# A change to a kernel

A Trainium2 kernel in raw Bass. Each change is traced through the code before it is run; then its result is given, and at the end why.

## The inputs

From the reference program:

~~~python
kernel_name = 'mk_seq_preln_d1_jaxref_r8_d210f3'
~~~

The reference program's inputs, by name, type and shape:

~~~text
L0_attn_hidden_states: float32 [8, 256, 256]
L0_attn_freqs_cis: float32 [256, 32]
L0_attn_Wq: float32 [256, 3072]
L0_attn_Wkv_a: float32 [256, 128]
L0_attn_kv_gamma: float32 [64]
L0_attn_kv_beta: float32 [64]
L0_attn_Wkv_b: float32 [64, 4096]
L0_attn_Wout: float32 [2048, 256]
L0_ffn_gate_w: float32 [256, 8]
L0_ffn_w_gate: float32 [8, 256, 176]
L0_ffn_w_up: float32 [8, 256, 176]
L0_ffn_w_down: float32 [8, 176, 256]
L0_ffn_sw_gate: float32 [256, 352]
L0_ffn_sw_up: float32 [256, 352]
L0_ffn_sw_down: float32 [352, 256]
~~~

## The kernel

This version passes the check below. Parts that the changes do not touch are left out, as marked.

~~~python
from contextlib import ExitStack
import concourse.bass as bass
from concourse import mybir
F32 = mybir.dt.float32
F32R = mybir.dt.float32r
I32 = mybir.dt.int32
ALU = mybir.AluOpType
ACT = mybir.ActivationFunctionType
AX = mybir.AxisListType
P = 128
B, S, D = 8, 256, 256
NT = S // P
KD = D // P
NH, DN, DR, DV, RANK = 16, 128, 64, 128, 64
DQK = DN + DR
NP = NH // 2
HR = DR // 2
PAIRS = B * NP
HEADS = B * NH
E, H = 8, 176
# ... lines 21 to 31 left out
ROOM = B * S
TILES = TOP * B * S // P + E - 1
ROWS = E * ROOM + P
WIDE = D + 2
TOKENS = B * S
FIRST = 4
def chunk_rows(m):
    return min(P, HS - m * P)
def flat2(t):
    return t[:, :, :].rearrange("p a b -> p (a b)")
def tile(j):
    return slice(j * P, (j + 1) * P)
class Events:
    def __init__(self, nc, ctx):
        def sem(name):
            return ctx.enter_context(nc.semaphore(name))
        self.in_loaded = [sem(f"in_loaded{b}") for b in range(B)]
        self.xf_stored = sem("xf_stored")
        self.scattered = [sem(f"scattered{n}") for n in range(2)]
# ... lines 51 to 58 stand in the diff
            sem, ("vara_done", "rsa_part", "rsa_done", "xha_done", "xa_turned", "xahi_done", "xalo_done"))
        self.kv_full, self.vark_done, self.rsk_part, self.rsk_done, self.kr_done, self.kn_done, self.kp_part, self.kp_done = map(
            sem, ("kv_full", "vark_done", "rsk_part", "rsk_done", "kr_done", "kn_done", "kp_part", "kp_done"))
        self.k_turned, self.khi_done, self.klo_done, self.kvhi_done, self.kvlo_done = map(
            sem, ("k_turned", "khi_done", "klo_done", "kvhi_done", "kvlo_done"))
        self.x2_done, self.varf_done, self.rsf_part, self.rsf_done, self.xhf_done, self.xf_turned, self.xfhi_done, self.xflo_done = map(
            sem, ("x2_done", "varf_done", "rsf_part", "rsf_done", "xhf_done", "xf_turned", "xfhi_done", "xflo_done"))
        self.logits_full, self.lmax_done, self.gate_exp_done, self.masks_done, self.rank_full, self.slots_done = map(
            sem, ("logits_full", "lmax_done", "gate_exp_done", "masks_done", "rank_full", "slots_done"))
        self.table_done = sem("table_done")
        self.tags_done, self.to_done, self.cleared = map(sem, ("tags_done", "to_done", "cleared"))
        self.gu_full, self.silu_done, self.unit_done, self.uhi_done, self.ulo_done, self.down_done, self.acc_done = map(
            sem, ("gu_full", "silu_done", "unit_done", "uhi_done", "ulo_done", "down_done", "acc_done"))
        self.xg_loaded = [sem(f"xg_loaded{n}") for n in range(4)]
        self.y_stored = [sem(f"y_stored{n}") for n in range(3)]
        self.xt_full, self.xthi_done, self.xtlo_done, self.g_full, self.act_done, self.u_done = map(
            sem, ("xt_full", "xthi_done", "xtlo_done", "g_full", "act_done", "u_done"))
        self.ut_full, self.uthi_done, self.utlo_done, self.y_full, self.y_done = map(
            sem, ("ut_full", "uthi_done", "utlo_done", "y_full", "y_done"))
        self.gathered = [sem(f"gathered{b}") for b in range(B)]
        self.fin_done = sem("fin_done")
        self.zeros_set, self.ones_set = sem("zeros_set"), sem("ones_set")
        self.part_in = [sem(f"part_in{n}") for n in range(PARTS + DOWNS)]
        self.part_hi, self.part_lo = sem("part_hi"), sem("part_lo")
        self.dve_step = sem("dve_step")
PARTS = 3 + 4 * KD
DOWNS = E // 2
class Layer:
    def __init__(self, nc, ctx):
        def sb(name, shape, dt=F32):
            return ctx.enter_context(nc.sbuf_tensor(name, shape, dt))
        def bank(name):
            return ctx.enter_context(nc.psum_tensor(name, [P, 2, S], F32))
# ... lines 92 to 94 left out
        with ExitStack() as early:
            self.wq_hi, self.wq_lo = (early.enter_context(nc.sbuf_tensor(f"wq_{x}", [P, KD, NH, P], F32R)) for x in ("hi", "lo"))
# ... lines 97 to 115 left out
        self.ident = sb("ident", [P, P])
        self.before = sb("before", [P, P], F32R)
        self.ones = sb("ones", [P, P], F32R)
        self.qcos = sb("qcos", [P, S])
        self.qsin = sb("qsin", [P, S])
# ... lines 121 to 148 left out
        self.xa = [sb(f"xa{n}", [P, 2, KD, S], F32R) for n in range(2)]
        self.xa_hi, self.xa_lo = ([t[:, n, :, :] for t in self.xa] for n in range(2))
        self.kT_hi, self.kT_lo = ([sb(f"kT_{x}{n}", [P, S], F32R) for n in range(2)] for x in ("hi", "lo"))
# ... lines 152 to 156 left out
        self.ps_o = bank("ps_o")
# ... lines 158 to 164 left out
def products(nc):
    def three(out, pairs, start=True, stop=True, skip=False):
        last = None
        terms = [t for sh, sl, mh, ml in pairs for t in ((sh, mh), (sh, ml), (sl, mh))]
        for n, (stat, mov) in enumerate(terms):
            last = nc.tensor.matmul(out, stat, mov, start=start and n == 0, stop=stop and n == len(terms) - 1,
                                    skip_group_check=skip)
        return last
    return three
def prepare_pe(nc, L, pe):
    ev, three = L.events, products(nc)
    def prep_turn(b):
# ... lines 177 to 181 left out
        for k in range(KD):
            for j in range(NT):
                last = nc.tensor.transpose(L.xa_spot(b)[:, k, tile(j)], L.xhat_a[:, j, tile(k)], L.ident[:, :])
        last.then_inc(ev.xa_turned, 1)
    def prep_kv(b):
        xa_hi, xa_lo = L.xa_hi[b % 2], L.xa_lo[b % 2]
        pe.wait_ge(ev.xalo_done, b + 1)
        for j in range(NT):
            last = three(L.kv_spot(b)[:, tile(j)],
# ... lines 191 to 193 left out
    def prep_k(b):
        pe.wait_ge(ev.kp_done, b + 1)
        for j in range(NT):
            last = nc.tensor.transpose(L.k_spot(b)[:, tile(j)], L.kp[:, j, :], L.ident[:, :])
        last.then_inc(ev.k_turned, 1)
    return prep_turn, prep_kv, prep_k
def prepare_act(nc, L, act):
    ev = L.events
    copy = lambda out, src: nc.scalar.activation(out, src, ACT.Copy)
    def prep_normal(b):
# ... lines 204 to 206 left out
        for j in range(NT):
            last = nc.scalar.activation(L.xhat_a[:, j, :], L.x2[:, b, j, :], ACT.Identity, scale=L.rstd_a[:, j:j + 1], bias=L.off_a[:, j:j + 1])
        last.then_inc(ev.xha_done, 1)
    def prep_x(b):
# ... lines 211 to 213 left out
        copy(L.xa_hi[b % 2], L.xa_spot(b)[:, :, :]).then_inc(ev.xahi_done, 1)
    def prep_k(b):
        act.wait_ge(ev.k_turned, b + 1)
        if b >= 2:
            act.wait_ge(ev.s_full, NH * (b - 1))
        copy(L.kT_hi[b % 2][:, :], L.k_spot(b)).then_inc(ev.khi_done, 1)
    return prep_normal, prep_x, prep_k
def chains(nc, L, dve):
    vec, bn = nc.vector, L.bn
# ... lines 223 to 230 left out
    def moments(src, mean, var, done):
        for j in range(NT):
            last = vec.bn_stats(bn[:, j, :], src(j))
        step(last, carry=True)
# ... lines 235 to 237 left out
        vec.tensor_scalar(mean[:, :, 0], mean[:, :, 0], -1.0, None, ALU.mult)
        vec.tensor_scalar(var[:, :], mean[:, :, 1], EPS, None, ALU.add).then_inc(done, 1)
    return step, moments, minus_hi
def prepare_dve(nc, L, dve):
    ev, vec = L.events, nc.vector
# ... lines 243 to 257 left out
    def prep_rot(b):
# ... lines 259 to 263 left out
        for n, (x, trig) in enumerate(((evens, L.kcos), (odds, L.ksin), (evens, L.ksin), (odds, L.kcos))):
            last = vec.tensor_tensor(krot[:, n, :, :], x, trig[:, :, :], ALU.mult)
        last.then_inc(ev.kr_done, 1)
    def prep_kn(b):
# ... lines 268 to 271 left out
        for j in range(NT):
            last = vec.tensor_scalar(kp[:, j, 0:RANK], L.kv_spot(b)[:, j * P:j * P + RANK], L.rstd_k[:, j:j + 1], L.off_k[:, j:j + 1],
                                     ALU.mult, ALU.add)
# ... lines 275 to 279 left out
def rounding(nc, L):
    gp, one = nc.gpsimd, L.one
    def hi_of(hi, src):
        ones = one[0:src.shape[0], 0:1]
        while ones.ndim < src.ndim:
            ones = ones.unsqueeze(1)
        return gp.tensor_tensor(hi, src, ones.to_broadcast(list(src.shape)), ALU.mult)
    return hi_of
def prepare_pool(nc, L, pool):
    ev, gp, hi_of = L.events, nc.gpsimd, rounding(nc, L)
    kp, krot = L.kp, L.krot
    def power(var, mean, rstd, off, ready, free, part, done, b):
# ... lines 292 to 296 left out
        gp.tensor_tensor(off[:, :], mean[:, :, 0], rstd[:, :], ALU.mult).then_inc(done, 1)
# ... lines 298 to 301 left out
    def prep_kp(b):
# ... lines 303 to 309 left out
        wide = lambda t: t[:, :].unsqueeze(1).to_broadcast([P, NT, RANK])
        gp.tensor_tensor(lat, lat, wide(L.gamma), ALU.mult).then_inc(ev.kp_part, 1)
        pool.wait_ge(ev.kp_part, b + 1)
        gp.tensor_tensor(lat, lat, wide(L.beta), ALU.add).then_inc(ev.kp_done, 1)
    def prep_latents(b):
        pool.wait_ge(ev.kp_done, b + 1)
        if b >= 2:
            pool.wait_ge(ev.pv_done, NH * (b - 1))
# ... lines 318 to 322 left out
def expert_parts(L, d):
    def part(which, src, *at, form=lambda t: t):
        hi, lo, raw = (t[at] for t in which)
# ... lines 326 to 332 left out
    def shared_down(rows, at, to):
        return part((L.sd_hi, L.sd_lo, L.sd_raw), d["sw_down"][at * P:at * P + (to - at - 1) * P + rows, :].rearrange("(c p) n -> p c n", p=rows),
                    slice(0, rows), slice(at, to), slice(0, D))
# ... lines 336 to 362 left out
class Front:
    def __init__(self, nc, L, sb, sem):
# ... lines 365 to 372 left out
        self.theta_in, self.small_in, self.scales_in = map(sem, ("theta_in", "small_in", "scales_in"))
        self.heads_in = [sem(f"heads_in{g}") for g in range(NH // GROUP)]
        self.ident_step, self.const_step, self.rope_hi, self.rope_lo = map(sem, ("ident_step", "const_step", "rope_hi", "rope_lo"))
        self.w_turned, self.w_evac, self.w_full, self.whi_done, self.wlo_done = map(sem, ("w_turned", "w_evac", "w_full", "whi_done", "wlo_done"))
        self.angle_step, self.angle_done, self.cos_angle, self.sin_done, self.cos_done, self.trig_turned, self.trig_set, self.small_hi = map(
            sem, ("angle_step", "angle_done", "cos_angle", "sin_done", "cos_done", "trig_turned", "trig_set", "small_hi"))
        self.made = L.ps_o, L.ps_y
# ... lines 380 to 388 left out
def front_sp(nc, L, F, d, sp):
    ev = L.events
    def load_x(b):
        sp.dma_start(L.x2[:, b, :, :], d["x"][b, :, :].rearrange("(j p) m -> p j m", p=P)).then_inc(ev.in_loaded[b], 16)
    def load_heads(g):
# ... lines 394 to 397 left out
        sp.dma_start(L.wkvb_raw[g % RING][:, :, :], d["Wkv_b"].rearrange("c (h n) -> c h n", h=NH)[:, heads, :]).then_inc(F.heads_in[g], 16)
        for k in range(KD):
            sp.dma_start(L.wq_raw[g % RING][:, k, :, :],
                         d["Wq"].rearrange("(k p) (h n) -> p k h n", p=P, h=NH)[:, k, heads, :]).then_inc(F.heads_in[g], 16)
# ... lines 402 to 406 left out
    for g in range(2, NH // GROUP):
# ... lines 408 to 413 left out
def front_act(nc, L, F, d, act, beside):
# ... lines 415 to 423 left out
    def trig():
        wide = lambda t: t[:, :, :].unsqueeze(2).to_broadcast([P, NT, 4, HR])
# ... lines 426 to 437 left out
    for h in range(NH):
        if h + 1 < NH:
# ... lines 440 to 450 left out
def front_pe(nc, L, F, pe, beside):
    pe.wait_ge(F.ident_step, 2)
    for n in range(40):
        nc.tensor.transpose(L.ps_t[0][:, 0, 0:P], L.ident[:, :], L.ident[:, :])
    def trig():
        pe.wait_ge(F.sin_done, 1)
        pe.wait_ge(F.cos_done, 1)
        for n, t in enumerate((F.cos4, F.sin4)):
            for j in range(NT):
                last = nc.tensor.transpose((L.ps_q, L.ps_m)[n][:, 0, tile(j)], t[:, j, :, :].rearrange("p r f -> p (r f)"), L.ident[:, :])
        last.then_inc(F.trig_turned, 1)
    def turn(h):
# ... lines 463 to 468 left out
        for k in range(KD):
            nc.tensor.transpose(to[:, tile(k)], L.wq_raw[g % RING][:, k, h % GROUP, 0:DN], L.ident[:, :])
        at = KD * P
        for part in (0, DN, DN):
            last = nc.tensor.transpose(to[:, at:at + RANK], L.wkvb_raw[g % RING][:, h % GROUP, part:part + DN], L.ident[0:RANK, 0:RANK])
            at += RANK
        last.then_inc(F.w_turned, 1)
    def multiply(h):
        pe.wait_ge(F.w_evac, h + 1)
        if h >= 2:
            pe.wait_ge(F.wlo_done, h - 1)
# ... lines 480 to 486 left out
    for h in range(NH):
        if h + 1 < NH:
# ... lines 489 to 491 left out
def front_dve(nc, L, F, dve, beside, clear):
    vec, ev = nc.vector, L.events
# ... lines 494 to 496 left out
    vec.memset(L.second[:, :], float(S))
# ... lines 498 to 504 left out
        last = vec.tensor_copy(L.kv_lo[n][:, :, 0:3:2, :], zeros)
# ... lines 506 to 516 left out
    step(vec.tensor_scalar(tu, th, 1.0 / two_pi, to_round, ALU.mult, ALU.add))
    step(vec.tensor_scalar(tu, tu, -to_round, None, ALU.add))
    step(vec.scalar_tensor_tensor(an, tu, -first, th, ALU.mult, ALU.add))
    step(vec.scalar_tensor_tensor(an, tu, -second, an, ALU.mult, ALU.add))
    step(vec.scalar_tensor_tensor(an, tu, -(two_pi - first - second), an, ALU.mult, ALU.add))
    vec.tensor_scalar(an, an, 3.1415925, -3.1415925, ALU.min, ALU.max).then_inc(F.angle_done, 1)
    dve.wait_ge(F.angle_done, 1)
    step(vec.scalar_tensor_tensor(tu, an, -1.0, an, ALU.mult, ALU.min))
# ... lines 525 to 531 left out
    at = E + ROOM // P
    for to in (L.tile_no, L.row_no, L.spare_row, L.token):
        vec.tensor_copy(to[:, :], F.counts_i[:, at:at + to.shape[1]])
        at += to.shape[1]
# ... lines 536 to 539 left out
    def trig():
        dve.wait_ge(F.trig_turned, 1)
        even, odd = slice(RANK, RANK + HR), slice(RANK + HR, RANK + DR)
        vec.tensor_scalar(L.qcos[RANK:P, :], L.ps_q[RANK:P, 0, :], SCALE, None, ALU.mult)
        vec.tensor_scalar(L.qsin[even, :], L.ps_m[even, 0, :], -SCALE, None, ALU.mult)
        vec.tensor_scalar(L.qsin[odd, :], L.ps_m[odd, 0, :], SCALE, None, ALU.mult).then_inc(F.trig_set, 1)
# ... lines 546 to 548 left out
    for h in range(NH):
# ... lines 550 to 554 left out
        vec.tensor_tensor(L.wo_lo[rows, h // 2, :], prod[rows, KD * RANK:KD * RANK + D],
                          L.wo_hi[rows, h // 2, :].bitcast(F32), ALU.subtract).then_inc(F.wlo_done, 1)
# ... lines 557 to 565 left out
def front_pool(nc, L, F, pool, beside):
    gp, ev = nc.gpsimd, L.events
    gp.memset(L.ident[:, :], 0.0).then_inc(F.ident_step, 1)
    pool.wait_ge(F.ident_step, 1)
    gp.affine_select(out=L.ident[:, :], in_=L.ident[:, :], compare_op=ALU.not_equal, fill=1.0, base=0,
# ... lines 571 to 574 left out
    at = 0
    for count, stride, base, down in ((E, ROOM, 0, 0), (ROOM // P, P, 0, 0), (TILES, 1, 0, 0), (1, 1, 0, 1), (TILES, P, TOP * TOKENS, 1),
                                      (NT, P, 0, 1)):
        gp.iota(F.counts_i[:, at:at + count], [[stride, count]], base=base, channel_multiplier=down).then_inc(F.const_step, 1)
        at += count
# ... lines 580 to 585 left out
    for g in range(NH // GROUP):
# ... lines 587 to 591 left out
def loop(nc, L, d):
    ev = L.events
    with ExitStack() as ctx:
# ... lines 595 to 598 left out
        xfs = nc.dram_tensor("normal_turned", (B, P, 2 * KD * S), F32, kind="Internal").ap()
        xhat_f, xhat_g = (sb(f"xhat_{x}", [P, NT, WIDE]) for x in "fg")
        xhat_of = [xhat_f, xhat_g] * (B // 2)
        xf = sb("xf", [P, 2, KD, S], F32R)
# ... lines 603 to 605 left out
        nmax = sb("nmax", [P, NH, NT])
        rsum = sb("rsum", [P, NH, NT])
# ... lines 608 to 613 left out
        rest1 = sb("rest1", [P, NT, 2 * E])
        rest2 = sb("rest2", [P, NT, 2 * E])
        both = sb("both", [P, NT, E], F32R)
        choice = sb("choice", [P, TOP, NT, E])
        where = sb("where", [P, NT, E])
        row_f = sb("row_f", [P, TOP, NT])
        with ExitStack() as attending:
            def at(name, shape, dt=F32):
                return attending.enter_context(nc.sbuf_tensor(name, shape, dt))
            qswap = [at(f"qswap{n}", [P, 2, S]) for n in range(2)]
            qf = [at(f"qf{n}", [P, 2, S]) for n in range(2)]
            q_hi, q_lo = ([at(f"q_{x}{n}", [P, 2, S], F32R) for n in range(2)] for x in ("hi", "lo"))
            probs = [at(f"probs{n}", [P, NT, S]) for n in range(3)]
            with ExitStack() as early:
                F = Front(nc, L, lambda name, shape, dt=F32: early.enter_context(nc.sbuf_tensor(name, shape, dt)),
# ... lines 629 to 636 stand in the diff
        u_hi, u_lo = ([sb(f"u_{x}{n}", [P, S], F32R) for n in range(3)] for x in ("hi", "lo"))
        act_g, u_g = ([sb(f"{name}{n}", [P, H]) for n in range(2)] for name in ("act_g", "u_g"))
        xg = [sb(f"xg{n}", [P, WIDE]) for n in range(4)]
        xt_hi, xt_lo = ([sb(f"xt_{x}{n}", [P, KD, P], F32R) for n in range(3)] for x in ("hi", "lo"))
        ut_hi, ut_lo = ([sb(f"ut_{x}{n}", [P, HC, P], F32R) for n in range(2)] for x in ("hi", "lo"))
        yb = [sb(f"yb{n}", [P, D]) for n in range(3)]
        passed, part = (sb(name, [P, TILES, E]) for name in ("passed", "part"))
        over = sb("over", [P, E, ROOM // P])
        counts = sb("counts", [P, E])
        n_tiles = sb("n_tiles", [P, E])
        last_tile = sb("last_tile", [P, E])
        jump = sb("jump", [P, E])
        expert_f, begun, taken, first_f, low, high, row_of, left_out = (sb(name, [P, TILES]) for name in (
            "expert_f", "begun", "taken", "first_f", "low", "high", "row_of", "left_out"))
        expert_i, row0_i = (sb(name, [1, TILES], I32) for name in ("expert_i", "row0_i"))
# ... lines 652 to 656 left out
        by_parts = dict(n=2, k=KD, s=S)
# ... lines 658 to 662 left out
        ps_x, ps_g, ps_u, ps_e = (L.ps_m, L.ps_q), (L.ps_o, L.ps_y), L.ps_t, L.ps_s
# ... lines 664 to 667 left out
        three = products(nc)
# ... lines 669 to 671 left out
        part_round.update({PAIRS - 3 + n: PARTS + n for n in range(3)})
        def batch(b):
            return 0 <= b < B
        def pair(g):
            return 0 <= g < PAIRS
        block = ctx.enter_context(nc.Block())
        @block.sync
        def _(sp):
# ... lines 680 to 683 left out
            def load_turned(b):
                if b < 2:
                    sp.wait_ge(ev.q_full, PAIRS - NP * (1 - b))
                elif b < 6:
                    sp.wait_ge(ev.out_done, PAIRS)
# ... lines 689 to 704 left out
            def clear():
                sp.wait_ge(ev.zeros_set, 3)
                sp.dma_start(xs[:, :].rearrange("(e n) m -> n e m", n=P)[:, 0:E * ROOM // P + 1:ROOM // P, :],
                             xhat_g[:, 0:1, :].to_broadcast([P, E + 1, WIDE])).then_inc(ev.cleared, 16)
            def gather(b):
                sp.dma_start(got[b][:, :, :, :].rearrange("p k j m -> p (k j) m"),
                             ys[b * TOP * S:(b + 1) * TOP * S, :].rearrange("(n p) m -> p n m", p=P)).then_inc(ev.gathered[b], 16)
            front_sp(nc, L, F, d, sp)
            clear()
            for g in range(PAIRS + NP):
                i, r = divmod(g, NP)
                if r == 7 and batch(i - 1):
                    store_turned(i - 1)
                if g == PAIRS - 7:
                    load_turned(0)
                if g == PAIRS - 4:
# ... lines 721 to 723 left out
                if g == PAIRS:
# ... lines 725 to 741 left out
        def _(pe):
            prep_turn, prep_kv, prep_k = prepare_pe(nc, L, pe)
            def query(g):
                i, p = divmod(g, NP)
                if p == 0:
                    pe.wait_ge(ev.xalo_done, i + 1)
                if i == 0:
                    pe.wait_ge(F.wlo_done, 2 * p + 2)
# ... lines 750 to 753 left out
                for n in range(2):
                    h = 2 * p + n
                    last = three(L.ps_q[:, n, :],
                                 [(L.wq_hi[:, k, h, :], L.wq_lo[:, k, h, :], xa_hi[:, k, :], xa_lo[:, k, :]) for k in range(KD)])
                last.then_inc(ev.q_full, 1)
            def scores(h):
                g, n = divmod(h, 2)
                i = g // NP
                pe.wait_ge(ev.qlo_done, g + 1)
                if g % NP == 0 and n == 0:
                    pe.wait_ge(ev.klo_done, i + 1)
                if h >= 2:
                    pe.wait_ge(ev.exp_done, h - 1)
                for j in range(NT):
                    last = three(L.ps_s[h % 2][:, j, :],
# ... lines 769 to 775 stand in the diff
                    for j in range(NT):
                        last = nc.tensor.transpose(turned[h % 2][:, c, tile(j)], probs[h % 3][:, j, tile(c)], L.ident[:, :])
                last.then_inc(ev.t_full, 1)
            def attend(h):
# ... lines 780 to 787 stand in the diff
                wide = "p n c -> p (n c)"
                last = three(L.ps_o[:, 0, :],
# ... lines 790 to 804 stand in the diff
                if p == 0 and i >= 1:
                    pe.wait_ge(ev.x2_done, i)
                for j in range(NT):
                    last = three(L.ps_y[:, j, :], [(o_hi[g % 2][:, tile(j)], o_lo[g % 2][:, tile(j)], L.wo_hi[:, p, :], L.wo_lo[:, p, :])],
                                 start=p == 0 and j == 0, stop=p == NP - 1, skip=True)
                last.then_inc(ev.out_done, 1)
            def turn_f(b):
                pe.wait_ge(ev.xhf_done, b + 1)
                if b + 2 < B:
                    pe.wait_ge(ev.klo_done, b + 3)
                else:
                    pe.wait_ge(ev.slots_done, b)
                for k in range(KD):
                    for j in range(NT):
                        last = nc.tensor.transpose(misc[:, k, tile(j)], xhat_of[b][:, j, tile(k)], L.ident[:, :])
                last.then_inc(ev.xf_turned, 1)
            def logits(b):
                pe.wait_ge(ev.xflo_done, b + 1)
                for j in range(NT):
                    last = three(misc[:, 0, j * E:(j + 1) * E],
                                 [(xf_hi[:, k, tile(j)], xf_lo[:, k, tile(j)], L.gw_hi[:, k, :], L.gw_lo[:, k, :]) for k in range(KD)])
                last.then_inc(ev.logits_full, 1)
            def rank(b):
                pe.wait_ge(ev.masks_done, b + 1)
                for n, (terms, at) in enumerate((([(L.before, 0)], 0), ([(L.ones, 0), (L.before, 1)], 1), ([(L.ones, 0), (L.ones, 1)], 2))):
                    for m, (stat, j) in enumerate(terms):
                        last = nc.tensor.matmul(misc[:, 0, at * E:(at + 1) * E], stat[:, :], both[:, j, :], start=m == 0, stop=m == len(terms) - 1)
                last.then_inc(ev.rank_full, 1)
            def gate_up(b, m):
# ... lines 834 to 836 left out
                if n == 0:
                    pe.wait_ge(ev.qcos_done, PAIRS)
                    pe.wait_ge(ev.part_lo, splits_upto(L, 2))
                elif n == 1:
                    pe.wait_ge(ev.exp_done, HEADS)
# ... lines 842 to 845 left out
                for g in range(2):
                    last = three(gu_spot(n)[0:rows, g, :],
# ... lines 848 to 850 left out
            def down(b, m):
                n = ES * b + m
                pe.wait_ge(ev.ulo_done, n + 1)
                if n == 0:
                    pe.wait_ge(ev.exp_done, HEADS)
# ... lines 856 to 858 left out
                for j in range(NT):
                    last = three(ps_d[b % 2][:, j, :], [(u_hi[n % 3][0:rows, tile(j)], u_lo[n % 3][0:rows, tile(j)],
# ... lines 861 to 863 left out
            def rows_turn(j):
# ... lines 865 to 867 left out
                for k in range(KD):
                    last = nc.tensor.transpose(ps_x[j % 2][:, 0, tile(k)], xg[j % 4][:, tile(k)], L.ident[:, :])
                last.then_inc(ev.xt_full, 1)
            experts = {}
            def rows_gate_up(j):
# ... lines 873 to 879 left out
                last = three(flat2(ps_g[j % 2])[:, 0:2 * H], [(xt_hi[j % 3][:, k, :], xt_lo[j % 3][:, k, :], *mgu[k]) for k in range(KD)])
                last.then_inc(ev.g_full, 1)
            def units_turn(j):
# ... lines 883 to 887 left out
                for c in range(HC):
                    last = nc.tensor.transpose(ps_u[j % 2][0:HK, 0, tile(c)], u_g[j % 2][:, c * HK:(c + 1) * HK], L.ident[:, :])
                last.then_inc(ev.ut_full, 1)
            def rows_down(j):
# ... lines 892 to 897 left out
                three(ps_e[j % 2][:, 0, :], [(ut_hi[j % 2][0:HK, c, :], ut_lo[j % 2][0:HK, c, :], *md[c]) for c in range(HC)]
# ... lines 899 to 911 left out
            for g in range(PAIRS):
                i, r = divmod(g, NP)
                if pair(g + 1):
                    scores(2 * (g + 1))
                if pair(g - 1):
                    turn(2 * (g - 1) + 1)
                if r == 1 and batch(i - 2):
                    rank(i - 2)
                if r == 2 and batch(i + 1):
                    prep_turn(i + 1)
                if r == 3 and batch(i + 1):
                    prep_kv(i + 1)
                if r == 5 and batch(i + 1):
                    prep_k(i + 1)
                if routed(i, r) == 6 and batch(i - 1):
                    turn_f(i - 1)
                if routed(i, r) == 7 and batch(i - 1):
                    logits(i - 1)
                if pair(g + 4):
# ... lines 931 to 938 stand in the diff
                    project(g - 3)
                turn(2 * g)
                if pair(g - 1):
                    attend(2 * (g - 1))
                    attend(2 * (g - 1) + 1)
# ... lines 944 to 950 stand in the diff
            gate_up(0, 2)
            gate_up(1, 0)
            project(PAIRS - 1)
            down(0, 0)
            gate_up(1, 1)
            rank(B - 2)
            down(0, 1)
            gate_up(1, 2)
            down(0, 2)
            turn_f(B - 1)
            gate_up(2, 0)
            logits(B - 1)
            down(1, 0)
            gate_up(2, 1)
# ... lines 965 to 991 left out
            for n in range(ES * FIRST, ES * B + 2):
                if n <= last:
# ... lines 994 to 997 left out
                    gate_up(*divmod(n, ES))
                if n >= ES * FIRST + 2:
                    down(*divmod(n - 2, ES))
        @block.scalar
        def _(act):
            copy = lambda out, src: nc.scalar.activation(out, src, ACT.Copy)
            prep_normal, prep_x, prep_k = prepare_act(nc, L, act)
            split_hi = part_hi(nc, L, act)
            def swap(g):
# ... lines 1007 to 1009 left out
                copy(qswap[g % 2][even, :, :], L.ps_q[odd, :, :])
                copy(qswap[g % 2][odd, :, :], L.ps_q[even, :, :]).then_inc(ev.qraw_done, 1)
            def query_hi(g):
                act.wait_ge(ev.qrot_done, g + 1)
                if g >= 2:
                    act.wait_ge(ev.s_full, 2 * g - 2)
                copy(q_hi[g % 2][:, :, :], qf[g % 2][:, :, :]).then_inc(ev.qhi_done, 1)
            def exps(h):
                act.wait_ge(ev.max_done, h + 1)
                if h >= 3:
                    act.wait_ge(ev.t_full, h - 2)
                for j in range(NT):
                    last = nc.scalar.activation(probs[h % 3][:, j, :], L.ps_s[h % 2][:, j, :], ACT.Exp,
                                                bias=nmax[:, h % NH, j:j + 1], accum_out=rsum[:, h % NH, j:j + 1])
                last.then_inc(ev.exp_done, 1)
            def probs_hi(h):
                act.wait_ge(ev.t_full, h + 1)
# ... lines 1027 to 1037 stand in the diff
                    act.wait_ge(ev.out_done, g - 1)
                copy(o_hi[g % 2][:, :], on[g % 2][:, :]).then_inc(ev.ohi_done, 1)
            def normal_f(b):
                act.wait_ge(ev.rsf_done, b + 1)
                if b == 1:
                    act.wait_ge(ev.cleared, 16)
                if b >= 2:
                    act.wait_ge(ev.scattered[b % 2], 64 * (b // 2))
                    act.wait_ge(ev.xf_turned, b - 1)
                for j in range(NT):
                    last = nc.scalar.activation(xhat_of[b][:, j, 0:D], L.x2[:, b, j, :], ACT.Identity, scale=rstd_f[:, j:j + 1], bias=off_f[:, j:j + 1])
                last.then_inc(ev.xhf_done, 1)
            def turned_hi(b):
                act.wait_ge(ev.xf_turned, b + 1)
                if b >= 1:
                    act.wait_ge(ev.xf_stored, 16 * b)
                    act.wait_ge(ev.logits_full, b)
                copy(xf_hi, misc[:, :, :]).then_inc(ev.xfhi_done, 1)
# ... lines 1056 to 1068 left out
            def unit_hi(b, m):
# ... lines 1070 to 1074 left out
                copy(u_hi[n % 3][0:rows, :], unit[n % 2][0:rows, :]).then_inc(ev.uhi_done, 1)
            def rows_hi(j):
# ... lines 1077 to 1079 left out
                copy(xt_hi[j % 3][:, :, :].rearrange("p k n -> p (k n)"), ps_x[j % 2][:, 0, :]).then_inc(ev.xthi_done, 1)
# ... lines 1081 to 1085 left out
            def units_hi(j):
# ... lines 1087 to 1089 left out
                copy(ut_hi[j % 2][0:HK, :, :].rearrange("p c n -> p (c n)"), ps_u[j % 2][0:HK, 0, :]).then_inc(ev.uthi_done, 1)
            def rows_out(j):
# ... lines 1092 to 1094 left out
                copy(yb[j % 3][:, :], ps_e[j % 2][:, 0, :]).then_inc(ev.y_done, 1)
            def beside(h):
                if h == 2:
                    prep_normal(0)
                if h == 3:
                    prep_x(0)
                if h in (6, 9, 12, 15):
                    swap(h // 3 - 2)
                if h in (10, 12):
                    query_hi(h // 2 - 5)
                if h == 10:
                    prep_k(0)
                if h == 14:
                    exps(0)
            front_act(nc, L, F, d, act, beside)
# ... lines 1110 to 1115 stand in the diff
                    probs_hi(2 * (g - 1) + 1)
                if pair(g - 2):
# ... lines 1118 to 1125 stand in the diff
                    prep_normal(i + 1)
                if g in part_round:
                    split_hi(part_round[g])
                if r == 2 and batch(i + 1):
                    prep_x(i + 1)
                if r == 5 and batch(i + 1):
                    prep_k(i + 1)
                if routed(i, r) == 6 and batch(i - 1):
                    turned_hi(i - 1)
                if routed(i, r) == 7 and batch(i - 1):
                    gate_exp(i - 1)
# ... lines 1137 to 1146 stand in the diff
            unit_hi(0, 1)
            silu(0, 2)
            silu(1, 0)
            unit_hi(0, 2)
            silu(1, 1)
            split_hi(PARTS + 3)
            normal_f(B - 1)
            unit_hi(1, 0)
            silu(1, 2)
            turned_hi(B - 1)
            unit_hi(1, 1)
            nc.scalar.activation(L.warm[:, :], L.one[:, :], ACT.Exp)
            gate_exp(B - 1)
            silu(2, 0)
            unit_hi(1, 2)
            silu(2, 1)
            unit_hi(2, 0)
            for n in range(2 * ES + 1, FIRST * ES - 2):
                silu(*divmod(n + 1, ES))
                unit_hi(*divmod(n, ES))
# ... lines 1167 to 1185 left out
        def _(dve):
            vec = nc.vector
            step, moments, minus_hi = chains(nc, L, dve)
            prep_moments, prep_x, prep_kv, prep_rot, prep_kn, prep_k = prepare_dve(nc, L, dve)
            split_lo = part_lo(nc, L, dve)
            def query_cos(g):
                dve.wait_ge(ev.qraw_done, g + 1)
                if g >= 2:
                    dve.wait_ge(ev.qlo_done, g - 1)
                vec.tensor_tensor(qf[g % 2][:, :, :], L.ps_q[:, :, :], L.qcos[:, :].unsqueeze(1).to_broadcast([P, 2, S]),
                                  ALU.mult).then_inc(ev.qcos_done, 1)
            def maxima(h):
                dve.wait_ge(ev.s_full, h + 1)
                vec.tensor_reduce(nmax[:, h % NH, :], L.ps_s[h % 2][:, :, :], AX.X, ALU.max, negate=True).then_inc(ev.max_done, 1)
            def inverse(g):
# ... lines 1201 to 1224 stand in the diff
            def moments_f(b):
                dve.wait_ge(ev.x2_done, b + 1)
                if b >= 1:
                    dve.wait_ge(ev.rsf_done, b)
                moments(lambda j: L.x2[:, b, j, :], mean_f, var_f, ev.varf_done)
            def turned_lo(b):
                dve.wait_ge(ev.xfhi_done, b + 1)
                minus_hi(xf_lo, misc[:, :, :], xf_hi).then_inc(ev.xflo_done, 1)
            def gate_max(b):
                dve.wait_ge(ev.logits_full, b + 1)
                vec.tensor_reduce(lmax[:, :], misc[:, 0, 0:NT * E].rearrange("p (j e) -> p j e", j=NT), AX.X, ALU.max,
                                  negate=True).then_inc(ev.lmax_done, 1)
            def masks(b):
                dve.wait_ge(ev.gate_exp_done, b + 1)
                step(vec.reciprocal(einv[:, :], esum[:, :]))
                step(vec.tensor_tensor(score[:, :, 0:E], eprob[:, :, :], einv[:, :].unsqueeze(2).to_broadcast([P, NT, E]), ALU.mult), carry=True)
# ... lines 1241 to 1244 left out
                step(vec.tensor_tensor(L.weight[:, b, :, TOP:E], L.weight[:, b, :, TOP:E],
                                       L.sentinel[:, 0:E - TOP].unsqueeze(1).to_broadcast([P, NT, E - TOP]), ALU.min), carry=True)
# ... lines 1247 to 1253 left out
            def places(b):
                dve.wait_ge(ev.rank_full, b + 1)
                got_rank = misc[:, 0, 0:3 * E].rearrange("p (n e) -> p n e", n=3)
                step(vec.tensor_tensor(where[:, :, :], got_rank[:, 0:NT, :], L.base[:, :].unsqueeze(1).to_broadcast([P, NT, E]), ALU.add))
                vec.tensor_tensor(L.base[:, :], got_rank[:, NT, :], L.base[:, :], ALU.add)
                dve.wait_ge(ev.masks_done, b + 1)
                for k in range(TOP):
                    last = vec.tensor_tensor(choice[:, k, :, :], choice[:, k, :, :], where[:, :, :], ALU.mult)
                step(last)
                step(vec.tensor_reduce(row_f[:, :, :], choice[:, :, :, :], AX.X, ALU.add))
                vec.tensor_copy(L.slots[:, b, :, :], row_f[:, :, :]).then_inc(ev.slots_done, 1)
                vec.tensor_copy(xhat_of[b][:, :, D + 1], row_f[:, 0, :]).then_inc(ev.tags_done, 1)
            def tokens(b):
# ... lines 1267 to 1270 left out
                vec.tensor_scalar(xhat_of[b][:, :, D], L.token[:, :], float(b * TOP * S), None, ALU.add).then_inc(ev.tags_done, 1)
            def by_expert(values):
                return values.unsqueeze(1).to_broadcast([P, TILES, E])
            def table_counts():
                step(vec.tensor_tensor(counts[:, :], L.base[:, :], L.first_row[:, :], ALU.subtract))
                vec.tensor_tensor(jump[:, 0:E - 1], counts[:, 1:E], counts[:, 0:E - 1], ALU.subtract)
                vec.tensor_scalar(jump[:, E - 1:E], counts[:, E - 1:E], -1.0, None, ALU.mult)
                step(vec.tensor_tensor(over[:, :, :], counts[:, :].unsqueeze(2).to_broadcast([P, E, ROOM // P]),
                                       L.steps16[:, :].unsqueeze(1).to_broadcast([P, E, ROOM // P]), ALU.is_gt))
                step(vec.tensor_reduce(n_tiles[:, :], over[:, :, :], AX.X, ALU.add))
                step(vec.tensor_tensor_scan(last_tile[:, :], L.ones[:, 0:E].bitcast(F32), n_tiles[:, :], 0.0, ALU.mult, ALU.add))
            def table_tiles():
                step(vec.tensor_tensor(passed[:, :, :], by_expert(last_tile[:, :]),
                                       L.tile_no[:, :].unsqueeze(2).to_broadcast([P, TILES, E]), ALU.is_le))
                step(vec.tensor_tensor(part[:, :, :], passed[:, :, :], by_expert(n_tiles[:, :]), ALU.mult))
                vec.tensor_reduce(begun[:, :], part[:, :, :], AX.X, ALU.add)
                step(vec.tensor_reduce(expert_f[:, :], passed[:, :, :], AX.X, ALU.add))
                vec.tensor_scalar(expert_i[:, :], expert_f[0:1, :], float(E - 1), None, ALU.min).then_inc(ev.table_done, 1)
            def table_rows():
                vec.tensor_tensor(first_f[:, :], L.tile_no[:, :], begun[:, :], ALU.subtract)
                step(vec.tensor_tensor(passed[:, :, :], passed[:, :, :], by_expert(jump[:, :]), ALU.mult))
                step(vec.tensor_reduce(taken[:, :], passed[:, :, :], AX.X, ALU.add))
                vec.tensor_scalar(first_f[:, :], first_f[:, :], float(P), None, ALU.mult)
# ... lines 1294 to 1296 left out
                step(vec.scalar_tensor_tensor(row_of[:, :], expert_f[:, :], float(ROOM), low[:, :], ALU.mult, ALU.add))
                vec.tensor_copy(row0_i[:, :], row_of[0:1, :]).then_inc(ev.table_done, 1)
            def leave_out():
# ... lines 1300 to 1302 left out
                vec.scalar_tensor_tensor(left_out[:, :], high[:, :], L.row_no[:, 0:1], L.spare_row[:, :], ALU.is_le, ALU.mult)
                step(vec.scalar_tensor_tensor(low[:, :], low[:, :], L.row_no[:, 0:1], L.spare_row[:, :], ALU.is_gt, ALU.mult))
                step(vec.tensor_tensor(left_out[:, :], left_out[:, :], low[:, :], ALU.max))
            def rows_to(j):
                dve.wait_ge(ev.xg_loaded[j % 4], 16 * (j // 4 + 1))
                x = xg[j % 4]
                step(vec.scalar_tensor_tensor(is_second[j % 2][:, :], x[:, D + 1:D + 2], row_of[:, j:j + 1], L.second[:, :], ALU.not_equal, ALU.mult))
                vec.scalar_tensor_tensor(to[:, j:j + 1], is_second[j % 2][:, :], x[:, D:D + 1], left_out[:, j:j + 1], ALU.add, ALU.max
                                         ).then_inc(ev.to_done, 1)
            def units(b, m):
# ... lines 1313 to 1317 left out
                vec.tensor_tensor(unit[n % 2][0:rows, :], gu_spot(n)[0:rows, 1, :], gate[n % 2][0:rows, :], ALU.mult).then_inc(ev.unit_done, 1)
# ... lines 1319 to 1333 left out
            def rows_units(j):
# ... lines 1335 to 1337 left out
                vec.tensor_tensor(u_g[j % 2][:, :], flat2(ps_g[j % 2])[:, H:2 * H], act_g[j % 2][:, :], ALU.mult).then_inc(ev.u_done, 1)
# ... lines 1339 to 1343 left out
            def finish(b, k):
# ... lines 1345 to 1348 left out
                for j in range(NT):
                    last = vec.scalar_tensor_tensor(L.x2[:, b, j, :], got[b][:, k, j, :], L.weight[:, b, j, k:k + 1], L.x2[:, b, j, :],
                                                    ALU.mult, ALU.add)
# ... lines 1352 to 1355 left out
            def clear():
# ... lines 1357 to 1359 left out
                vec.tensor_copy(score[:, :, E:2 * E], L.sentinel[:, :].unsqueeze(1).to_broadcast([P, NT, E]))
                vec.tensor_copy(first[:, :, 1:E], L.sentinel[:, 0:E - 1].unsqueeze(1).to_broadcast([P, NT, E - 1])
# ... lines 1362 to 1368 left out
                    prep_kv(0)
                    prep_rot(0)
                if h == 6:
                    prep_kn(0)
                if h in (6, 9, 12):
                    query_cos(h // 3 - 2)
                if h == 10:
                    prep_k(0)
                if h == 13:
                    maxima(0)
                if h == 14:
                    maxima(1)
            front_dve(nc, L, F, dve, beside, clear)
            for g in range(PAIRS):
# ... lines 1383 to 1394 stand in the diff
                if r == 2 and batch(i - 1):
                    residual(i - 1)
                if r == 3 and batch(i + 1):
                    prep_kv(i + 1)
                if r == 4 and batch(i + 1):
                    prep_rot(i + 1)
                if r == 3 and batch(i - 1):
                    moments_f(i - 1)
                if r == 5 and batch(i + 2):
                    prep_moments(i + 2)
                if g == 0:
                    prep_moments(1)
                if r == 0 and batch(i - 2):
                    masks(i - 2)
                if g in part_round:
                    split_lo(part_round[g])
                if r == 2 and batch(i + 1):
                    prep_x(i + 1)
                if r == 5 and batch(i + 1):
                    prep_k(i + 1)
                if routed(i, r) == 6 and batch(i - 1):
                    turned_lo(i - 1)
                if routed(i, r) == 7 and batch(i - 1):
                    gate_max(i - 1)
                if r == 5 and batch(i - 1):
                    tokens(i - 1)
                if r == 4 and batch(i + 1):
                    prep_kn(i + 1)
                if r == 1 and batch(i - 2):
# ... lines 1424 to 1436 stand in the diff
            units(1, 0)
            unit_lo(0, 2)
            residual(B - 1)
            moments_f(B - 1)
            units(1, 1)
            places(B - 2)
            tokens(B - 1)
            unit_lo(1, 0)
            units(1, 2)
            split_lo(PARTS + 3)
            turned_lo(B - 1)
            accumulate(0)
            unit_lo(1, 1)
            gate_max(B - 1)
# ... lines 1451 to 1484 left out
            for n in range(ES * FIRST, ES * B + 1):
                if n < ES * B:
                    units(*divmod(n, ES))
                if n in finished:
                    finish(finished[n], 0)
                if n < ES * B:
                    unit_lo(*divmod(n, ES))
# ... lines 1492 to 1496 left out
        def _(pool):
# ... lines 1498 to 1502 left out
            def rotate(g):
                pool.wait_ge(ev.qraw_done, g + 1)
                qs, to = qswap[g % 2][:, :, :], qf[g % 2][:, :, :]
                gp.tensor_tensor(qs, qs, L.qsin[:, :].unsqueeze(1).to_broadcast([P, 2, S]), ALU.mult).then_inc(ev.qrot_part, 1)
# ... lines 1507 to 1512 left out
            def attended_lo(g):
                pool.wait_ge(ev.ohi_done, g + 1)
                gp.tensor_tensor(o_lo[g % 2][:, :], on[g % 2][:, :], o_hi[g % 2][:, :].bitcast(F32), ALU.subtract).then_inc(ev.olo_done, 1)
            def scatter(b, n):
# ... lines 1517 to 1522 left out
                k, j = divmod(n, NT)
# ... lines 1524 to 1548 left out
            for g in range(PAIRS):
                i, r = divmod(g, NP)
# ... lines 1551 to 1562 left out
                if pair(g - 3):
                    attended_lo(g - 3)
                if pair(g + 3):
                    rotate(g + 3)
                if pair(g + 2):
# ... lines 1568 to 1573 left out
            attended_lo(PAIRS - 3)
            attended_lo(PAIRS - 2)
            attended_lo(PAIRS - 1)
# ... lines 1577 to 1584 left out
        L = Layer(nc, ctx)
        L.parts = expert_parts(L, d)
# ... lines 1587 to 1591 left out
def kernel(**inputs):
# ... lines 1593 to 1601 left out
    d["out"] = nc.dram_tensor("out_dram", (B, S, D), F32, kind="ExternalOutput").ap()
# ... lines 1603 to 1605 left out
~~~

## The check

Each version is built for the chip and then run in the instruction-level simulator with its race detector on. The run must end, and the outputs must be finite and agree with the reference within bounds. A version can fail by a data race, a semaphore race, a deadlock, NaN or inf, wrong values, a read of memory that it has not written, or a refusal by the build. The simulator fills memory that was never written with NaN and refuses most reads of bytes that still belong to an earlier tile. The race detector takes semaphore waits and drains, with what follows from them, as order. Queue order serves between TensorE's matmuls and transposes, except in the row-tile case below; on another engine it does not order a compute instruction's write after an earlier compute instruction's read, whatever the distance. It also counts as data races, when nothing orders them, two engines on one PSUM bank and 32-partition quadrant, reads included; two matmuls from different row tiles of one tiling mode into one bank and quadrant; and two Pool instructions in which different Q7 cores both read or both write the same 16 partitions, the cores being counted from each operand's start partition. A wait on an engine's compute instruction covers its earlier compute instructions. Most reads of SBUF or PSUM bytes last written under another tensor's name are refused, padding included.

## Change 1, to the kernel above

~~~diff
--- before.py
+++ after.py
@@ -51,8 +51,8 @@
         self.out_stored = sem("out_stored")
         self.q_full, self.qraw_done, self.qcos_done, self.qrot_part, self.qrot_done, self.qhi_done, self.qlo_done = map(
             sem, ("q_full", "qraw_done", "qcos_done", "qrot_part", "qrot_done", "qhi_done", "qlo_done"))
-        self.small_inv, self.rinv_done, self.norm_full, self.norm_done, self.on_done, self.ohi_done, self.olo_done, self.out_done = map(
-            sem, ("small_inv", "rinv_done", "norm_full", "norm_done", "on_done", "ohi_done", "olo_done", "out_done"))
+        self.small_inv, self.scaled, self.on_done, self.ohi_done, self.olo_done, self.out_done = map(
+            sem, ("small_inv", "scaled", "on_done", "ohi_done", "olo_done", "out_done"))
         self.s_full, self.max_done, self.exp_done = map(sem, ("s_full", "max_done", "exp_done"))
         self.t_full, self.phi_done, self.plo_done, self.pv_done = map(sem, ("t_full", "phi_done", "plo_done", "pv_done"))
         self.vara_done, self.rsa_part, self.rsa_done, self.xha_done, self.xa_turned, self.xahi_done, self.xalo_done = map(
@@ -629,8 +629,6 @@
                           lambda name: ctx.enter_context(nc.semaphore(name)))
             pT_hi, pT_lo = ([at(f"pT_{x}{n}", [P, NT, S], F32R) for n in range(3)] for x in ("hi", "lo"))
             rinv_1 = [at(f"rinv_1{n}", [P, NT, 2]) for n in range(2)]
-            rinv = [at(f"rinv{n}", [P, NT, 2, RANK]) for n in range(2)]
-            norm = at("norm", [P, S])
             on = [at(f"on{n}", [P, S]) for n in range(2)]
             o_hi, o_lo = ([at(f"o_{x}{n}", [P, S], F32R) for n in range(2)] for x in ("hi", "lo"))
         gate, unit = ([sb(f"{name}{n}", [P, S]) for n in range(2)] for name in ("gate", "unit"))
@@ -769,7 +767,7 @@
                                  [(q_hi[g % 2][:, n, tile(j)], q_lo[g % 2][:, n, tile(j)], L.kT_hi[i % 2][:, :], L.kT_lo[i % 2][:, :])])
                 last.then_inc(ev.s_full, 1)
             def turn(h):
-                pe.wait_ge(ev.exp_done, h + 1)
+                pe.wait_ge(ev.scaled, h + 1)
                 if h >= 2:
                     pe.wait_ge(ev.plo_done, h - 1)
                 for c in range(NT):
@@ -780,8 +778,10 @@
                 g, n = divmod(h, 2)
                 i = g // NP
                 pe.wait_ge(ev.plo_done, h + 1)
-                if n == 0:
-                    pe.wait_ge(ev.norm_done, g + 1)
+                if h == 0:
+                    pe.wait_ge(F.wlo_done, NH)
+                if n == 0 and g >= 1:
+                    pe.wait_ge(ev.on_done, g)
                 if n == 0 and g % NP == 0:
                     pe.wait_ge(ev.kvlo_done, i + 1)
                 hi, lo = L.kv_hi[i % 2], L.kv_lo[i % 2]
@@ -790,15 +790,6 @@
                              [(hi[:, c, half[n], :].rearrange(wide), lo[:, c, half[n], :].rearrange(wide),
                                pT_hi[h % 3][:, c, :], pT_lo[h % 3][:, c, :]) for c in range(NT)], start=n == 0, stop=n == 1, skip=True)
                 last.then_inc(ev.pv_done, 1)
-            def norms(g):
-                if g == 0:
-                    pe.wait_ge(F.wlo_done, NH)
-                pe.wait_ge(ev.rinv_done, g + 1)
-                if g >= 1:
-                    pe.wait_ge(ev.on_done, g)
-                for j in range(NT):
-                    last = nc.tensor.transpose(L.ps_o[:, 1, tile(j)], rinv[g % 2][:, j, :, :].rearrange("p n c -> p (n c)"), L.ident[:, :])
-                last.then_inc(ev.norm_full, 1)
             def project(g):
                 i, p = divmod(g, NP)
                 pe.wait_ge(ev.olo_done, g + 1)
@@ -931,8 +922,6 @@
                     query(g + 4)
                 if g == PAIRS - 1:
                     gate_up(0, 0)
-                if pair(g - 1):
-                    norms(g - 1)
                 if pair(g + 1):
                     scores(2 * (g + 1) + 1)
                 if pair(g - 3):
@@ -944,7 +933,6 @@
             gate_up(0, 1)
             turn(HEADS - 1)
             project(PAIRS - 3)
-            norms(PAIRS - 1)
             attend(HEADS - 2)
             attend(HEADS - 1)
             project(PAIRS - 2)
@@ -1027,11 +1015,11 @@
                 if h >= 3:
                     act.wait_ge(ev.pv_done, h - 2)
                 copy(pT_hi[h % 3][:, :, :], turned[h % 2][:, :, :]).then_inc(ev.phi_done, 1)
-            def norm_out(g):
-                act.wait_ge(ev.norm_full, g + 1)
-                if g >= 1:
-                    act.wait_ge(ev.on_done, g)
-                copy(norm[:, :], L.ps_o[:, 1, :]).then_inc(ev.norm_done, 1)
+            def attended(g):
+                act.wait_ge(ev.pv_done, 2 * g + 2)
+                if g >= 2:
+                    act.wait_ge(ev.olo_done, g - 1)
+                copy(on[g % 2][:, :], L.ps_o[:, 0, :]).then_inc(ev.on_done, 1)
             def attended_hi(g):
                 act.wait_ge(ev.on_done, g + 1)
                 if g >= 2:
@@ -1110,6 +1098,8 @@
             for g in range(PAIRS):
                 i, r = divmod(g, NP)
                 exps(2 * g + 1)
+                if pair(g - 2):
+                    attended(g - 2)
                 if pair(g + 2):
                     query_hi(g + 2)
                 if pair(g - 1):
@@ -1118,8 +1108,6 @@
                     attended_hi(g - 2)
                 if pair(g + 1):
                     exps(2 * (g + 1))
-                if pair(g - 1):
-                    norm_out(g - 1)
                 if r == 4 and batch(i - 1):
                     normal_f(i - 1)
                 if (r == 0 and i >= 1 or g == 1) and batch(i + 1):
@@ -1137,10 +1125,11 @@
                 if pair(g + 4):
                     swap(g + 4)
                 probs_hi(2 * g)
+            attended(PAIRS - 2)
             probs_hi(HEADS - 1)
             attended_hi(PAIRS - 2)
             silu(0, 0)
-            norm_out(PAIRS - 1)
+            attended(PAIRS - 1)
             silu(0, 1)
             unit_hi(0, 0)
             attended_hi(PAIRS - 1)
@@ -1201,24 +1190,17 @@
                 p = g % NP
                 dve.wait_ge(ev.exp_done, 2 * g + 2)
                 if g >= 2:
-                    dve.wait_ge(ev.rinv_done, g - 1)
+                    dve.wait_ge(ev.scaled, 2 * g - 2)
                 vec.reciprocal(rinv_1[g % 2][:, :, :], rsum[:, 2 * p:2 * p + 2, :].rearrange("p n j -> p j n")).then_inc(ev.small_inv, 1)
-            def spread(g):
+            def scale(h):
+                g, n = divmod(h, 2)
                 dve.wait_ge(ev.small_inv, g + 1)
-                if g >= 2:
-                    dve.wait_ge(ev.norm_full, g - 1)
-                vec.tensor_reduce(rinv[g % 2][:, :, :, :].rearrange("p j n c -> p (j n) c"),
-                                  rinv_1[g % 2][:, :, :].rearrange("p j n -> p (j n)").unsqueeze(2).unsqueeze(3).to_broadcast([P, 2 * NT, RANK, 1]),
-                                  AX.X, ALU.max).then_inc(ev.rinv_done, 1)
+                for j in range(NT):
+                    last = vec.tensor_scalar(probs[h % 3][:, j, :], probs[h % 3][:, j, :], rinv_1[g % 2][:, j, n:n + 1], None, ALU.mult)
+                last.then_inc(ev.scaled, 1)
             def probs_lo(h):
                 dve.wait_ge(ev.phi_done, h + 1)
                 minus_hi(pT_lo[h % 3][:, :, :], turned[h % 2][:, :, :], pT_hi[h % 3][:, :, :]).then_inc(ev.plo_done, 1)
-            def attended(g):
-                dve.wait_ge(ev.pv_done, 2 * g + 2)
-                dve.wait_ge(ev.norm_done, g + 1)
-                if g >= 2:
-                    dve.wait_ge(ev.olo_done, g - 1)
-                vec.tensor_tensor(on[g % 2][:, :], L.ps_o[:, 0, :], norm[:, :], ALU.mult).then_inc(ev.on_done, 1)
             def residual(b):
                 dve.wait_ge(ev.out_done, NP * (b + 1))
                 vec.tensor_tensor(L.x2[:, b, :, :], L.ps_y[:, :, :], L.x2[:, b, :, :], ALU.add).then_inc(ev.x2_done, 1)
@@ -1383,12 +1365,11 @@
                 i, r = divmod(g, NP)
                 if pair(g + 3):
                     query_cos(g + 3)
-                if pair(g - 2):
-                    attended(g - 2)
                 inverse(g)
                 if pair(g + 1):
                     maxima(2 * (g + 1))
-                spread(g)
+                scale(2 * g)
+                scale(2 * g + 1)
                 if pair(g - 1):
                     probs_lo(2 * (g - 1))
                     probs_lo(2 * (g - 1) + 1)
@@ -1424,13 +1405,11 @@
                     places(i - 2)
                 if pair(g + 1):
                     maxima(2 * (g + 1) + 1)
-            attended(PAIRS - 2)
             probs_lo(HEADS - 2)
             probs_lo(HEADS - 1)
             units(0, 0)
             units(0, 1)
             unit_lo(0, 0)
-            attended(PAIRS - 1)
             unit_lo(0, 1)
             units(0, 2)
             masks(B - 2)
~~~

### Trace

1. Hunks in order.
 - Events drops `rinv_done`, `norm_full`, `norm_done` and adds `scaled`.
 - The SBUF tensors `rinv` (2 × 1 KiB) and `norm` (1 KiB) go, so `on`, `o_hi`, `o_lo` move lower.
 - `turn(h)` waits on `scaled` instead of `exp_done`.
 - `attend` takes over the `F.wlo_done` wait and waits `on_done >= g` instead of `norm_done`.
 - `norms` and its calls go (PE, `ps_o[:, 1, :]`).
 - On ACT, `norm_out` is replaced by `attended`, a Copy of `ps_o[:, 0, :]` into `on`, with new call places.
 - On DVE, `inverse` waits on `scaled`, `spread` becomes `scale` (in place on `probs`), and `attended` leaves.

2. Values. `exps` writes `probs[h % 3][:, j, :]` from `ps_s[h % 2][:, j, :]`, where j is the query tile, and accumulates `rsum[:, h % NH, j]`. `inverse` writes `rinv_1` as p, j, n. `scale` multiplies `probs[h % 3][:, j, :]` by `rinv_1[g % 2][:, j, n:n + 1]`. Head 5 has g=2, n=1, and reads reciprocal 5's column for each j. Dividing each query row before the transpose equals dividing the output column afterwards, so plain Copy into `on` gives the same product up to rounding. The values agree.

3. Legality of the new operands. `tensor_scalar` has fp32 SBUF input and output and one [P, 1] fp32 pointer, all starting at partition 0. Input and output are the same range exactly, not a shifted overlap, so the split between two read ports described in the Trainium skill's VectorE page does no harm. The Copy reads PSUM on ScalarE and writes fp32 SBUF, which is allowed.

4. Is the pointer scalar visible when read? The skill's VectorE page says a same-engine read after write needs a semaphore. `scale` does `dve.wait_ge(ev.small_inv, g + 1)`, and `small_inv` is incremented by that reciprocal. This closes it.

5. Reuse of `rinv_1`. `inverse(2)` waits `scaled >= 2`, which is scale(0) and scale(1), the readers of slot 0. `inverse(63)` waits 124, which covers scale(122) and scale(123), the readers of pair 61. The count is exact. Both j instructions are covered because the increment is on the last and a wait covers earlier ones.

6. Reuse of `probs`. DVE passed `exp_done >= 2 * g + 2` in `inverse(g)`, so both heads are written before scaling. `turn(h)` waits `scaled >= h + 1`. `exps(h)` for h=3 waits `t_full >= 1`, so turn(0) has read slot 0, after its scaling. The same holds at h=127: `t_full >= 125`. No unordered access remains.

7. PSUM bank of `ps_o`. PE writes it in `attend`, and ACT reads it in `attended(g)` after `pv_done >= 2 * g + 2`. For g=1, attend(2) waits `on_done >= 1`, so the ACT read of pair 0 is over before PE enters the bank. For g=63 the wait is 63. The front's use through `self.made = L.ps_o, L.ps_y` is closed at h=0 by `F.wlo_done >= NH`, the same wait `norms(0)` held. `project(0)` writes `ps_y` later on PE and inherits it. Accumulation: head 2g starts the group, head 2g+1 continues on the same columns, and no transpose now touches the bank between them, so the written-bits stay set.

8. `on`, `o_hi`, `o_lo`. `attended(g)` from g=2 waits `olo_done >= g - 1`, the Pool read of `on` for pair g-2. Pool waited on `ohi_done`, so the ACT read of that slot is ordered too. `attended_hi` still waits on `on_done`, now a self-wait on ACT with `attended(g - 2)` issued before it in the same round. After the loop, `attended(PAIRS - 2)` precedes `attended_hi(PAIRS - 2)`, and `attended(PAIRS - 1)` precedes its partner.

9. Deadlock in a middle round, g=10.
 - PE: scores(22), turn(19), prep_turn(2), query(14), scores(23), project(7), turn(20), attend(18), attend(19).
 - turn(20) needs `scaled` 21, hence inverse(10), hence exps(21), the first item of ACT round 10. exps(21) needs `t_full` 19 (turn(18), PE round 9) and maxima(21) (end of DVE round 9, scores(21) in PE round 9).
 - DVE meets maxima(22) before scale(20); scores(22) leads PE round 10 and needs only `exp_done` 21.
 - turn(19) needs `scaled` 20, from DVE round 9.
 - ACT attended(8) needs `pv_done` 18, attend(17) in PE round 9, which needs probs_lo(17) in DVE round 9 and probs_hi(17) in ACT round 9.
 - attend(18) needs `on_done` 9, exactly attended(8) of ACT round 10.
 No cycle closes.

10. Does round 0 start? query_cos(3) needs swap(3), which ACT's `beside` runs at h=15. inverse(0) needs exps(1), first in ACT's loop, with maxima(1) already run in `beside`. maxima(2) needs scores(2), needing `exp_done` 1 from exps(0) in `beside`. Then scale(0) frees turn(0). The round starts.

11. The last round and tail. PE runs gate_up(0, 1), turn(127), project(61), attend(126), attend(127). attend(126) needs `on_done` 63, from `attended(PAIRS - 2)`, right after ACT's loop, whose `pv_done` 126 came from PE round 63. attended(63) needs attend(127), which needs probs_lo(127), issued on DVE before any `units`. ACT's silu(0, 1) now waits behind attend(127), but nothing PE does up to attend(127) in the printed order needs it. The waits of gate_up at lines 842 to 845 are left out.

12. Moved addresses. `on` falls where `rinv` lay and `o_*` partly where `norm` and `on` lay; front tensors may have used those bytes before. The first `on` write follows `pv_done` 2, hence attend(0), `F.wlo_done` NH, scale(0) and all earlier PE and DVE work, so it is ordered no earlier than spread(0) was. At the other end, tensors made after `attending` closes reuse the bytes. The printed early writers (`gate`, `unit`, `u_*`, about 10 KiB) lie below `probs`, whose offset is unchanged. Accumulation follows `down(0, 0)`, which PE issues after project(63), and that waits `olo_done` 64. Total space falls. The tensors at lines 652 to 656 are left out.

13. Waits removed with DVE `attended`: `pv_done` no longer reaches DVE directly. probs_lo(h) overwrites `pT_lo[h % 3]`, read by attend(h-3). It waits `phi_done >= h + 1`, and probs_hi(h) waited `pv_done >= h - 2`, which is attend(h-3). This closes transitively. `rsum` rewritten a batch later is behind `max_done`, which follows the old reciprocal on DVE.

14. Forecast: no fault is found in the printed lines. The riskiest new access is the ACT read of `ps_o` in `attended` against the next pair's matmuls, closed by `pe.wait_ge(ev.on_done, g)`. Next is the in-place scaling, closed by `scaled` in `turn`. What remains is the unseen lines.

Verdict before the run: it passes the check (chance of passing: 88 in 100).

### Result

The version passed the check.

## Why change 1 passed

A near version failed with a data race:

~~~text
PsumBankConflict: PSUM bank conflict (core 0): PE WRITE(ps_o) and the earlier Activation READ(ps_o) both use PSUM bank 6, partitions 0-31, and nothing orders them: the earlier instruction is Activation instruction #97 and engine PE is only synchronized with Activation instructions through #96.
Prior Instruction I-8692 : ACT Activation wait:S[pv_done]>=2 out=[dt.float32@on0_set:[[256, 128], [1, 256]]] in=[dt.float32@ps_o_set:[[512, 128], [1, 256]], 0, 1, 0] func=ActivationFunctionType.Copy  update:S[on_done]++1
[cut]
~~~

From that version to this one:

~~~diff
--- before.py
+++ after.py
@@ -781,11 +781,11 @@
                 if h == 0:
                     pe.wait_ge(F.wlo_done, NH)
-                if n == 0 and g >= 2:
-                    pe.wait_ge(ev.on_done, g - 1)
+                if n == 0 and g >= 1:
+                    pe.wait_ge(ev.on_done, g)
                 if n == 0 and g % NP == 0:
                     pe.wait_ge(ev.kvlo_done, i + 1)
                 hi, lo = L.kv_hi[i % 2], L.kv_lo[i % 2]
                 wide = "p n c -> p (n c)"
-                last = three(L.ps_o[:, g % 2, :],
+                last = three(L.ps_o[:, 0, :],
                              [(hi[:, c, half[n], :].rearrange(wide), lo[:, c, half[n], :].rearrange(wide),
                                pT_hi[h % 3][:, c, :], pT_lo[h % 3][:, c, :]) for c in range(NT)], start=n == 0, stop=n == 1, skip=True)
@@ -1020,5 +1020,5 @@
                 if g >= 2:
                     act.wait_ge(ev.olo_done, g - 1)
-                copy(on[g % 2][:, :], L.ps_o[:, g % 2, :]).then_inc(ev.on_done, 1)
+                copy(on[g % 2][:, :], L.ps_o[:, 0, :]).then_inc(ev.on_done, 1)
             def attended_hi(g):
                 act.wait_ge(ev.on_done, g + 1)
~~~

The riskiest place is `ps_o`: PE writes the next pair there while ACT copies the previous one out. In the passing version `pe.wait_ge(ev.on_done, g)`, at n == 0 and g >= 1, holds attend(2) until attended(0) has finished. In the other direction `act.wait_ge(ev.pv_done, 2 * g + 2)` holds the copy until the pair's matmuls end.

The near version alternated halves with `L.ps_o[:, g % 2, :]` and waited only from g >= 2, for `on_done` g - 1. At g = 1 there was no such wait. The halves are not separate banks: `bank` makes [P, 2, S] fp32, so 2 × 256 × 4 = 2048 bytes, exactly the 2 KiB of one bank on the Trainium skill's PSUM page. That page's rule decides the case: two engines on one bank and quadrant collide, even at disjoint columns.

The message agrees. The Activation read with `pv_done` >= 2, updating `on_done`, is attended(0); PE was synchronized only through Activation #96, one short of #97. The PE instruction is not named; it is likely the first matmul of attend(2). On a chip such a collision raises `PSUM_COLLISION`, by that page; not run. The in-place scaling is closed separately, by `scaled` in `turn`.

The trace in hindsight. The forecast was right. Step 7 decided it: it matches `on_done` >= 1 at g = 1 with attended(0).

Step 9 is false where it says scores(22) "needs only `exp_done` 21". With h = 22, g = 11, `scores` also waits `qlo_done` >= 12. The pass shows that this wait is met.

Steps 11 and 12 rested partly on left-out lines: the waits in `gate_up` and the tensors made after `attending` closes. The pass settles both for this simulator run, with no deadlock in the tail and no refused or racing read at the moved addresses.

To carry over. When a PSUM read moves to another engine, or a double buffer inside one PSUM tensor is considered, count the bytes: two halves within one 2 KiB bank and on the same quadrant still need the full wait between a writer and a reader on two engines.
